# A change to a kernel

A Trainium2 kernel in Tile for eight cores. Each change is traced through the code before it is run; then its result is given, and at the end why.

## The inputs

From the reference program:

~~~python
kernel_name = 'mk_decoder_postln_d1_seqx_r8_91e4fd'
~~~

The reference program's inputs, by name, type and shape, before any split over the cores:

~~~text
x: bfloat16 [64, 64, 256]
ctx_2048: bfloat16 [64, 64, 256]
L0_attn_W_Q: bfloat16 [16, 256, 16]
L0_attn_W_K: bfloat16 [16, 256, 16]
L0_attn_W_V: bfloat16 [16, 256, 16]
L0_attn_W_G: bfloat16 [256, 256]
L0_attn_W_O: bfloat16 [256, 256]
L0_attn_gn_weight: bfloat16 [256]
L0_attn_gn_bias: bfloat16 [256]
L0_xattn_Wq: bfloat16 [256, 256]
L0_xattn_Wk: bfloat16 [64, 256]
L0_xattn_Wv: bfloat16 [64, 256]
L0_xattn_Wfc: bfloat16 [256, 256]
L0_xattn_bfc: bfloat16 [256]
L0_ffn_w1: bfloat16 [1024, 256]
L0_ffn_b1: bfloat16 [1024]
L0_ffn_w2: bfloat16 [256, 1024]
L0_ffn_b2: bfloat16 [256]
~~~

## The kernel

This version passes the check below.

~~~python
from contextlib import ExitStack
import ml_dtypes
import numpy as np
from concourse import bass, mybir
from concourse.libnrt import PhysicalAddress
from concourse.replica_groups import get_dma_mask_from_physical, logical_to_physical_core_id
BF = mybir.dt.bfloat16
FP = mybir.dt.float32
ALU = mybir.AluOpType
ACT = mybir.ActivationFunctionType
AX = mybir.AxisListType
ET = mybir.EngineType
SHIFT = 20.0
CORES = ("core_a", "core_b", "hbm")
def input_shard_spec():
    return {
        "x": (CORES, None, None),
        "ctx_2048": (CORES, None, None),
        "L0_ffn_w1": (CORES, None),
        "L0_ffn_w2": (None, CORES),
    }
def _tables():
    S, d, nh = 64, 16, 16
    half = d // 2
    f = np.float64
    xscale = (np.arange(0, d, 2, dtype=f) + 0.4 * d) / (1.4 * d)
    pos = np.arange(S, dtype=f)
    scale = xscale[None, :] ** (pos[:, None] / 64)
    inv = 1.0 / 10000.0 ** (np.arange(half, dtype=f) / half)
    sinu = pos[:, None] * inv[None, :]
    sin, cos = np.sin(sinu), np.cos(sinu)
    gam = 1.0 - np.exp(np.linspace(np.log(1.0 / 32), np.log(1.0 / 64), nh))
    sgn = np.where(np.arange(d) % 2 == 0, -1.0, 1.0)
    dup = lambda t: np.repeat(t, 2, axis=-1)
    out = np.zeros((128, 4, 2, S))
    for c in range(2):
        for nl in range(8):
            n = c * 8 + nl
            rows = slice(nl * 16, nl * 16 + 16)
            gq = (gam[n] ** pos)[:, None]
            gk = (gam[n] ** (-pos))[:, None]
            out[rows, 0, c] = (dup(cos * scale) * gq).T
            out[rows, 1, c] = (dup(sin * scale) * gq * sgn).T
            out[rows, 2, c] = (dup(cos / scale) * gk).T
            out[rows, 3, c] = (dup(sin / scale) * gk * sgn).T
    return out.reshape(128, 512)
def _consts():
    p = np.arange(128)
    ident = np.eye(128)
    blk = (p[:, None] // 16 == p[None, :] // 16) / 16.0
    causal = (np.arange(64)[None, :] >= (p % 64)[:, None]).astype(float)
    par = (p[:, None] // 16) % 2 == np.arange(2)[None, :]
    quad = (p[:, None] // 8) % 4 == np.arange(4)[None, :]
    pad = np.zeros((128, 2))
    cen = (np.eye(256) - 1.0 / 256).reshape(128, 512)
    return np.concatenate([ident, blk, causal, par, quad, pad, _tables(), cen], axis=1).astype(ml_dtypes.bfloat16)
C_HEAD = 328
C_TAB = 840
C_END = 1352
ORDER = """
msk_::0:0 xt0::0:0 xte0:A:0:0 rl0::0:0 xt1::1:0 rr1:G:0:0 xte1:D:0:0 xpkc0::2:0 rr0:A:0:0 xmkc0::0:0 rl1::0:0
xpks0::3:0 xpkc1::0:0 g0::1:0 ga0::0:0 xmks0::0:0 g1::2:0 ga1::0:0 kka0:G:0:0 xpqs0::3:0 xpqc0::1:0 tbl::0:0
kzm0:G:0:0 kv::2:0 xmkc1::0:0 wvp::0:0 xpks1::0:0 kve:A:0:0 xmqs0::0:0 xpqs1::3:0 xmqc0::0:0 ct1::1:0 s_00::0:0
wvs::0:0 wfr:A:0:0 xmks1::0:0 vt::2:0 s_01::1:0 xmqs1::0:0 vte::0:0 m00::0:0 ct0::0:0 v0::3:0 cte1:A:0:0
xpqc1::2:0 kvd:G:0:0 kka1:G:0:0 cte0:A:0:0 ve0:A:0:0 v1::1:0 ve1:A:0:0 kxp0::0:0 m01::0:0 kzm1:G:0:0 y0::3:0
ysq0::0:0 xmqc1::0:0 s_11::0:0 kxp1::2:0 wop::0:0 kxe0:A:0:0 s_10::1:0 gn0::1:0 m11::0:0 wos1:G:0:0 kxe1:A:0:0
vxp::0:0 gnl0::0:0 oa0::2:0 m10::0:0 y1::1:0 yga0::0:0 gya0::0:0 wos0:G:0:0 vb_::3:0 vbe::0:0 vxe:A:0:0
ysq1::0:0 ob0::0:0 gn1::0:0 ab_::0:0 oa1::3:0 yga1::0:0 lsq01::0:0 lv01::1:0 gnl1::0:0 gya1::0:0 wxp::0:0
ll01::0:0 wxe:D:0:0 ob1::0:0 wfp::1:0 lsq11::0:0 kzp0::0:0 lx01::0:0 xq0::0:0 cc1::0:0 kzp1::0:0 x1ba0::0:0
lv11::2:0 xqe0:D:0:0 t1::0:0 ll11::0:0 xs11::0:0 t2::0:0 wfe:D:0:0 lx11::0:0 t3::0:0 xe_11::0:0 xs01::1:0
t40::0:0 xe_01::0:0 t41::0:0 xq1::2:0 xs00::0:0 xe_00::0:0 x1ba1::0:0 xs10::1:0 xqe1:D:0:0 xe_10::0:0 t5::1:0
xs21::0:0 xe_21::0:0 xv0::3:0 xs20::1:0 t6:D:0:0 xr0::0:0 xv1::0:0 xe_20::0:0 xr1::0:0 fa0::0:0 xs31::0:0
xo0::2:0 xs30::1:0 fb0::1:0 xoe0:D:0:0 xe_31::0:0 xv2::3:0 fc0::0:0 xe_30::0:0 cc2::0:0 xf0::0:0 exo::0:0
xv3::2:0 xr2::0:0 cond0::1:0 lsq02::0:0 lv02::1:0 xr3::0:0 xo1::3:0 fa1::0:0 ll02::0:0 xoe1:D:0:0 fb1::2:0
fc1::0:0 lx02::0:0 xf1::1:0 cond1::3:0 lsq12::0:0 lv12::3:0 ll12::0:0 tbg::0:0 fu02::2:0 fu00::0:0 lx12::0:0
fg00::0:0 fu01::3:0 fg01::0:0 fg02::0:0 fu10::1:0 fu03::0:0 fd00::0:0 fd01::0:0 fd02::0:0 fg03::0:0 x2ba0::0:0
x2ba1::0:0 fg10::0:0 fd03::0:0 ba01::0:0 fu11::3:0 fg11::0:0 fu12::2:0 fu13::0:0 ba00::0:0 fd10::1:0 bp_01::0:0
bn01::0:0 bp_00::0:0 bn00::0:0 ex0::0:0 fg12::0:0 fe10::1:0 fe11::0:0 fg13::0:0 fd11::0:0 fe12::0:0 fe13::0:0
fd12::0:0 tbl3::0:0 ba11::0:0 fd13::0:0 bl1::0:0 ba10::0:0 bn11::0:0 bl0::0:0 bn10::0:0 ex1::0:0
"""
def kernel(tc, ins, outs):
    nc = tc.nc
    V, A, G, PE = nc.vector, nc.scalar, nc.gpsimd, nc.tensor
    groups = [list(range(8))]
    cdram = nc.inline_tensor(_consts(), name="ktab")
    out = outs[0]
    with (
        tc.sbuf_pool(name="sb", bufs=1) as sb,
        tc.psum_pool(name="psc", bufs=1) as psc,
        tc.psum_pool(name="pmm", bufs=1) as pmm,
        tc.manual_schedule(engines={ET.PE, ET.Activation, ET.DVE, ET.Pool, ET.SP}),
    ):
        cur = ["", 0, 0]
        def mm(shape, dt=FP):
            t = pmm.tile(shape, dt, name="mmt", tag=f"mm{cur[1]}")
            if cur[2]:
                flat = t[:].rearrange("p a b -> p (a b)") if len(shape) == 3 else t[:]
                for _ in range(cur[2]):
                    PE.matmul(flat, wz[:, 0:128], wz[:], start=True, stop=True)
            return t
        def sc():
            t = psc.tile([128, 2, 512], FP, name="sct", tag=f"sc{cur[1]}")
            for _ in range(cur[2]):
                PE.matmul(t[:, 0, :], wz[:, 0:128], wz[:], start=True, stop=True)
            return t
        def T(name, shape, dt=BF):
            return sb.tile(shape, dt, name=name)
        def rows2(key):
            return ins[key][:, :].rearrange("(c p) e -> p c e", p=128)
        def heads_src(name):
            return ins["L0_attn_" + name][:, :, :].rearrange("n (p c) d -> p n (c d)", c=2)
        xn = T("xn", [128, 4, 256])
        con = T("con", [128, C_END])
        w1n = T("w1n", [128, 256])
        w2n = T("w2n", [128, 2, 128])
        wk = T("wk", [128, 16, 2, 16])
        wq = T("wq", [128, 16, 2, 16])
        wv = T("wv", [128, 16, 2, 16])
        wg = T("wg", [128, 2, 256])
        cn = T("cn", [128, 4, 256])
        wkv = T("wkv", [128, 256])
        wo = T("wo", [128, 2, 256])
        wxq = T("wxq", [128, 2, 256])
        wfc = T("wfc", [128, 2, 256])
        vrow = T("vrow", [16, 128])
        xsrc = ins["x"][:, :, :].rearrange("b s h -> (b s) h").rearrange("(t p) h -> p t h", p=128)
        flat = "p n c d -> p n (c d)"
        nc.sync.dma_start(out=xn[:, 0:2, :], in_=xsrc[:, 0:2, :])
        nc.scalar.dma_start(out=con[:, 0:C_HEAD], in_=cdram[:, 0:C_HEAD])
        nc.sync.dma_start(out=xn[:, 2:4, :], in_=xsrc[:, 2:4, :])
        A.preload_act_table_set("silu_and_others")
        nc.scalar.dma_start(out=wk[:].rearrange(flat), in_=heads_src("W_K"))
        G.dma_start(out=w1n[:], in_=ins["L0_ffn_w1"][:, :])
        nc.sync.dma_start(out=con[:, C_HEAD:C_TAB], in_=cdram[:, C_HEAD:C_TAB])
        nc.sync.dma_start(out=wq[:].rearrange(flat), in_=heads_src("W_Q"))
        G.dma_start(out=w2n[:], in_=rows2("L0_ffn_w2"))
        nc.sync.dma_start(out=wg[:], in_=ins["L0_attn_W_G"][:, :].rearrange("(p c) e -> p c e", c=2))
        nc.sync.dma_start(out=wv[:].rearrange(flat), in_=heads_src("W_V"))
        nc.sync.dma_start(out=cn[:], in_=ins["ctx_2048"][:, :, :].rearrange("b s h -> (b s) h").rearrange("(t p) h -> p t h", p=128))
        nc.sync.dma_start(out=wkv[0:64, :], in_=ins["L0_xattn_Wk"][:, :])
        nc.sync.dma_start(out=wkv[64:128, :], in_=ins["L0_xattn_Wv"][:, :])
        nc.sync.dma_start(out=con[:, C_TAB:C_END], in_=cdram[:, C_TAB:C_END])
        nc.sync.dma_start(out=wo[:], in_=rows2("L0_attn_W_O"))
        nc.sync.dma_start(out=wxq[:], in_=rows2("L0_xattn_Wq"))
        nc.sync.dma_start(out=wfc[:], in_=ins["L0_xattn_Wfc"][:, :].rearrange("(p c) e -> p c e", c=2))
        for key, lo, n in (("L0_ffn_b1", 0, 8), ("L0_attn_gn_weight", 8, 2), ("L0_attn_gn_bias", 10, 2), ("L0_xattn_bfc", 12, 2), ("L0_ffn_b2", 14, 2)):
            G.dma_start(out=vrow[lo:lo + n, :], in_=ins[key][:].rearrange("(c p) -> c p", p=128))
        ident = con[:, 0:128]
        blk = con[:, 128:256]
        causal = con[:, 256:320]
        tab = con[:, C_HEAD:C_TAB].rearrange("p (k c s) -> p k c s", k=4, c=2)
        cen = con[:, C_TAB:C_END].rearrange("p (c e) -> p c e", c=2)
        wz = T("wz", [128, 512])
        V.memset(wz[:], 0.0)
        ones = T("ones", [128, 128])
        V.memset(ones[:], 1.0 / 256)
        onec = T("onec", [128, 1])
        V.memset(onec[:], 1.0)
        onef = T("onef", [128, 128], FP)
        V.memset(onef[:], 1.0)
        onerow = T("onerow", [1, 128])
        V.memset(onerow[:], 1.0)
        eps = T("eps", [128, 1], FP)
        V.memset(eps[:], 1e-5)
        shf = T("shf", [128, 1], FP)
        V.memset(shf[:], -SHIFT)
        mhalf = T("mhalf", [128, 1], FP)
        V.memset(mhalf[:], -0.5)
        onesb = T("onesb", [128, 128])
        V.memset(onesb[:], 1.0)
        vb = T("vb", [128, 8, 8, 32])
        V.memset(vb[:], 0.0)
        vx = T("vx", [128, 8, 8, 2, 9])
        V.memset(vx[:], 0.0)
        for j in range(2):
            V.memset(vx[64 * j:64 * j + 64, :, :, j, 8:9], 1.0)
        wps = mm([128, 512])
        for _ in range(6):
            PE.matmul(wps[:], wz[:, 0:128], wz[:], start=True, stop=True)
        msk = T("msk", [128, 6], FP)
        par, quad = msk[:, 0:2], msk[:, 2:6]
        ab = T("ab", [128, 2], FP)
        aball = T("aball", [128, 8, 2], FP)
        xT = T("xT", [128, 2, 512])
        cT = T("cT", [128, 2, 512])
        kz = T("kz", [128, 2, 8, 2, 64])
        qc = T("qc", [128, 2, 512])
        qs = T("qs", [128, 2, 512])
        kc = T("kc", [128, 2, 512])
        ks = T("ks", [128, 2, 512])
        kk = T("kk", [128, 2, 512])
        gate = T("gate", [128, 2, 512])
        ret = T("ret", [128, 2, 4, 8, 64])
        gy = T("gy", [128, 2, 512])
        yg = T("yg", [128, 2, 512])
        x1T = T("x1T", [128, 2, 512])
        x1b = T("x1b", [128, 2, 512])
        x2T = T("x2T", [128, 2, 512])
        sq = T("sq", [128, 3, 2, 512])
        rs = T("rs", [128, 3, 2, 512], FP)
        rb = T("rb", [128, 3, 2, 512])
        wvc = T("wvc", [128, 2, 256])
        wow = T("wow", [128, 2, 256])
        wob = T("wob", [128, 2, 256])
        wkvT = T("wkvT", [128, 2, 128])
        wkd = T("wkd", [128, 2, 8, 4, 8])
        wxqT = T("wxqT", [128, 2, 256])
        wfcT = T("wfcT", [128, 2, 256])
        kx = T("kx", [128, 2, 512])
        kzx = T("kzx", [128, 2, 8, 4, 64])
        vecf = T("vecf", [128, 16], FP)
        bfcc = T("bfcc", [128, 2], FP)
        def HS(hf):
            return slice(hf * 256, hf * 256 + 256)
        P = {}
        atoms = {}
        def at(fn, *args):
            atoms[fn.__name__ + "".join(str(a) for a in args)] = lambda: fn(*args)
        def cp(dst, src):
            (V.tensor_copy if cur[0] == "D" else A.copy)(dst, src)
        def proj(w, src, hf):
            ps = mm([128, 2, 256])
            for co in range(2):
                for c in range(2):
                    PE.matmul(ps[:, co, :], w[:, c, co * 128:(co + 1) * 128], src[:, c, HS(hf)], start=(c == 0), stop=(c == 1))
            return ps
        def transp4(src, hf, strided):
            ps = mm([128, 2, 256], BF)
            for tt in range(2):
                s = src[:, 2 * hf + tt, :]
                s = s.rearrange("p (m c) -> p c m", c=2) if strided else s.rearrange("p (c m) -> p c m", c=2)
                for c in range(2):
                    PE.transpose(ps[:, c, tt * 128:(tt + 1) * 128], s[:, c, :], ident)
            return ps
        def msk_():
            V.tensor_copy(msk[:], con[:, 320:326])
        def xt(hf):
            P["xt", hf] = transp4(xn, hf, True)
        def xte(hf):
            cp(xT[:, :, HS(hf)], P["xt", hf][:])
        wkk, wkr, wqq, wqr = (T(n, [128, 2, 256]) for n in ("wkk", "wkr", "wqq", "wqr"))
        def rl(k):
            t, w = ((wkk, wk), (wqq, wq))[k]
            V.tensor_copy(t[:].rearrange("p c (n d) -> p n c d", d=16), w[:])
        def rr(k):
            t, w = ((wkr, wk), (wqr, wq))[k]
            for c in range(2):
                (G.tensor_copy if cur[0] == "G" else A.copy)(
                    t[:, c, :].rearrange("p (n m two) -> p n m two", m=8, two=2),
                    w[:, :, c, :].rearrange("p n (m two) -> p n m two", two=2)[:, :, :, ::-1],
                )
        XP = {"kc": (kc, wkk, 2), "ks": (ks, wkr, 3), "qc": (qc, wqq, 0), "qs": (qs, wqr, 1)}
        def xp(k, hf):
            P[k, hf] = proj(XP[k][1], xT, hf)
        def tabm(k, dst, src, hf):
            V.tensor_tensor(
                dst.rearrange("p c (b s) -> p c b s", s=64),
                src.rearrange("p c (b s) -> p c b s", s=64),
                tab[:, k, :, :].unsqueeze(2).broadcast_to([128, 2, 4, 64]),
                ALU.mult,
            )
        def xm(k, hf):
            tabm(XP[k][2], XP[k][0][:, :, HS(hf)], P[k, hf][:], hf)
        xev = T("xev", [128, 4, 2, 256])
        def xe(k, hf):
            A.copy(xev[:, XP[k][2], :, :], P[k, hf][:])
        def xm2(k, hf):
            tabm(XP[k][2], XP[k][0][:, :, HS(hf)], xev[:, XP[k][2], :, :], hf)
        def kka(hf):
            (G if cur[0] == "G" else V).tensor_tensor(kk[:, :, HS(hf)], kc[:, :, HS(hf)], ks[:, :, HS(hf)], ALU.add)
        def kzm(hf):
            for v in range(2):
                args = (kz[:, :, hf * 4:hf * 4 + 4, v, :], kk[:, :, HS(hf)].rearrange("p c (b s) -> p c b s", s=64), par[:, v:v + 1])
                if cur[0] == "G":
                    G.tensor_scalar(*args, 1.0, ALU.mult, ALU.mult)
                else:
                    V.tensor_scalar(*args, None, ALU.mult)
        def g(hf):
            P["g", hf] = proj(wg, xT, hf)
        def ga(hf):
            A.activation(gate[:, :, HS(hf)], P["g", hf][:], ACT.Silu)
        def tbl():
            P["tab"] = "e"
            A.preload_act_table_set("natural_log_exp_and_others")
        def wvp():
            vm = T("vm", [128, 32], FP)
            V.tensor_reduce(out=vm[:], in_=wv[:].rearrange("p n c d -> p (n c) d"), axis=AX.X, op=ALU.add)
            vm2 = T("vm2", [128, 16, 2])
            V.tensor_scalar(vm2[:].rearrange("p n c -> p (n c)"), vm[:], 1.0 / 16, None, ALU.mult)
            P["vm2"] = vm2
        def wvs():
            G.tensor_tensor(
                wvc[:].rearrange("p c (n d) -> p n c d", d=16), wv[:],
                P["vm2"][:].unsqueeze(3).broadcast_to([128, 16, 2, 16]), ALU.subtract)
        def v(hf):
            pV = mm([128, 4, 128])
            P["v", hf] = pV
            for b in range(4):
                for c in range(2):
                    for u in range(2):
                        PE.matmul(
                            pV[64 * u:64 * u + 64, b, :],
                            xT[:, c, hf * 256 + b * 64:hf * 256 + b * 64 + 64],
                            wvc[:, c, :].rearrange("p (q two d) -> p q two d", two=2, d=16)[:, :, u, :],
                            start=(c == 0), stop=(c == 1),
                        )
        def ve(hf):
            pV = P["v", hf]
            for u in range(2):
                cp(vb[64 * u:64 * u + 64, hf * 4:hf * 4 + 4, :, 16 * u:16 * u + 16], pV[64 * u:64 * u + 64, :, :].rearrange("p b (q d) -> p b q d", d=16))
        def s_(hf, rp):
            ps = sc()
            P["s", hf, rp] = ps
            for b in range(4):
                for c in range(2):
                    tok = slice(hf * 256 + b * 64, hf * 256 + b * 64 + 64)
                    for i, q in enumerate((qc, qs)):
                        for r in (2 * rp, 2 * rp + 1):
                            rows = slice(32 * r, 32 * r + 32)
                            o = ps[:, r % 2, (b * 2 + c) * 64:(b * 2 + c) * 64 + 64]
                            lw = kz[rows, c, hf * 4 + b, :, :].rearrange("p a k -> p (a k)")
                            PE.matmul(o, lw, q[rows, c, tok], start=(i == 0), stop=(i == 1), tile_position=(32 * r, 0))
        def m(hf, rp):
            V.tensor_tensor(
                ret[:, hf, 2 * rp:2 * rp + 2, :, :].rearrange("p r k s -> p (r k) s"),
                P["s", hf, rp][:].rearrange("p r (k s) -> p (r k) s", s=64),
                causal.unsqueeze(1).broadcast_to([128, 16, 64]),
                ALU.mult,
            )
        def y(hf):
            pY = mm([128, 2, 256])
            P["y", hf] = pY
            for rp in range(2):
                for c in range(2):
                    for b in range(4):
                        for r in (2 * rp, 2 * rp + 1):
                            PE.matmul(pY[32 * r:32 * r + 32, c, b * 64:b * 64 + 64], vb[:, hf * 4 + b, c * 4 + r, :], ret[:, hf, r, b * 2 + c, :], start=True, stop=True, tile_position=(0, 32 * r))
        def ysq(hf):
            A.activation(sq[:, 0, :, HS(hf)], P["y", hf][:], ACT.Square)
        def yga(hf):
            V.tensor_tensor(yg[:, :, HS(hf)], P["y", hf][:], gate[:, :, HS(hf)], ALU.mult)
        def gn(hf):
            pv = mm([128, 2, 256])
            P["gn", hf] = pv
            for c in range(2):
                PE.matmul(pv[:, c, :], blk, sq[:, 0, c, HS(hf)], start=True, stop=True)
        def gnl(hf):
            hs = HS(hf)
            A.activation(rs[:, 0, :, hs], P["gn", hf][:], ACT.Ln, bias=eps[:])
            A.activation(rb[:, 0, :, hs], rs[:, 0, :, hs], ACT.Exp, scale=-0.5)
        def gya(hf):
            hs = HS(hf)
            V.tensor_tensor(gy[:, :, hs], yg[:, :, hs], rb[:, 0, :, hs], ALU.mult)
        vecb = T("vecb", [128, 16])
        def vt():
            pt = mm([128, 16], BF)
            P["vt"] = pt
            PE.transpose(pt[:], vrow[:], ident[0:16, 0:16])
        def vte():
            A.copy(vecb[:], P["vt"][:])
            A.copy(vecf[:], vecb[:])
        def vb_():
            pb = mm([128, 1])
            P["vb"] = pb
            for c in range(2):
                PE.matmul(pb[:], ones[:], vecb[:, 12 + c:13 + c], start=(c == 0), stop=(c == 1))
        def vbe():
            V.tensor_tensor(bfcc[:], vecf[:, 12:14], P["vb"][:].broadcast_to([128, 2]), ALU.subtract)
        def wop():
            om = T("om", [128, 2], FP)
            V.tensor_reduce(out=om[:], in_=wo[:], axis=AX.X, op=ALU.add)
            om2 = T("om2", [128, 2], FP)
            V.tensor_scalar(om2[:], om[:], 1.0 / 256, None, ALU.mult)
            P["om2"] = om2
            nb = T("nb", [128, 4], FP)
            P["nb"] = nb
            V.scalar_tensor_tensor(nb[:].rearrange("p (k c) -> p k c", k=2), om[:].unsqueeze(1).broadcast_to([128, 2, 2]), -1.0 / 256, vecf[:, 8:12].rearrange("p (k c) -> p k c", k=2), ALU.mult, ALU.mult)
        def wos(k):
            om2 = P["om2"]
            for c in range(2):
                t = (wow, wob)[k]
                j = 8 + 2 * k + c
                if cur[0] == "G":
                    G.tensor_scalar(t[:, c, :], wo[:, c, :], vecf[:, j:j + 1], P["nb"][:, 2 * k + c:2 * k + c + 1], ALU.mult, ALU.add)
                    continue
                V.tensor_scalar(t[:, c, :], wo[:, c, :], om2[:, c:c + 1], vecf[:, j:j + 1], ALU.subtract, ALU.mult)
        def oa(hf):
            pr = mm([128, 2, 256])
            P["pr", hf] = pr
            for co in range(2):
                cs = slice(co * 128, co * 128 + 128)
                for k, (w, src) in enumerate(((cen, xT), (wob, gate))):
                    for c in range(2):
                        PE.matmul(pr[:, co, :], w[:, c, cs], src[:, c, HS(hf)], start=(k == 0 and c == 0 and co == 0), stop=False)
        def ob(hf):
            pr = P["pr", hf]
            for co in range(2):
                for c in range(2):
                    PE.matmul(pr[:, co, :], wow[:, c, co * 128:co * 128 + 128], gy[:, c, HS(hf)], start=False, stop=(c == 1 and co == 1))
        def lsq(hf, slot):
            A.activation(sq[:, slot, :, HS(hf)], P["pr", hf][:], ACT.Square)
        def lv(hf, slot):
            pv = mm([128, 256])
            P["lv", hf] = pv
            for c in range(2):
                PE.matmul(pv[:], ones[:], sq[:, slot, c, HS(hf)], start=(c == 0), stop=(c == 1))
        def ll(hf, slot):
            hs = HS(hf)
            A.activation(rs[:, slot, 0, hs], P["lv", hf][:], ACT.Ln, bias=eps[:])
            A.activation(rb[:, slot, 0, hs], rs[:, slot, 0, hs], ACT.Exp, scale=-0.5)
        def lx(hf, slot):
            hs = HS(hf)
            dst = (None, x1T, x2T)[slot]
            V.tensor_tensor(dst[:, :, hs], P["pr", hf][:], rb[:, slot, 0:1, hs].broadcast_to([128, 2, 256]), ALU.mult)
        def x1ba(hf):
            for c in range(2):
                G.tensor_scalar(x1b[:, c, HS(hf)], x1T[:, c, HS(hf)], 1.0, bfcc[:, c:c + 1], ALU.mult, ALU.add)
        ve2 = T("ve2", [128, 2, 2], FP)
        rd2 = T("rd2", [128, 2, 2], FP)
        diag = T("diag", [128, 2, 2, 128])
        def tv(hf):
            pv = mm([128, 2])
            P["tv", hf] = pv
            for t in range(2):
                for c in range(2):
                    tok = slice(hf * 256 + t * 128, hf * 256 + t * 128 + 128)
                    PE.matmul(pv[:, t:t + 1], sq[:, 2, c, tok], ones[:, 0:1], start=(c == 0), stop=(c == 1))
        def tve(hf):
            V.tensor_scalar(ve2[:, hf, :], P["tv", hf][:], 1e-5, None, ALU.add)
        def tpw(hf):
            G.tensor_tensor(rd2[:, hf, :], ve2[:, hf, :], mhalf[:].broadcast_to([128, 2]), ALU.pow)
        def tdg(hf):
            for t in range(2):
                V.tensor_scalar(diag[:, hf, t, :], ident, rd2[:, hf, t:t + 1], None, ALU.mult)
        def tb(hf):
            pb = mm([128, 1, 256])
            P["tb", hf] = pb
            PE.matmul(pb[:, 0, :], onesb[:], diag[:, hf, :, :].rearrange("p t k -> p (t k)"), start=True, stop=True)
        def tbe(hf):
            cp(rb[:, 2, 0, HS(hf)], P["tb", hf][:, 0, :])
        def ct(hf):
            P["ct", hf] = transp4(cn, hf, False)
        def cte(hf):
            cp(cT[:, :, HS(hf)], P["ct", hf][:])
        def kv():
            ps = mm([128, 2, 128], BF)
            P["kv"] = ps
            for c in range(2):
                PE.transpose(ps[:, c, :], wkv[:, c * 128:(c + 1) * 128], ident)
        def kve():
            cp(wkvT[:], P["kv"][:])
        def kvd():
            for c in range(2):
                (G.tensor_copy if cur[0] == "G" else A.copy)(wkd[:, c, :, :, :], wkvT[:, c, 0:64].rearrange("p (g d) -> p g d", d=8).unsqueeze(2).broadcast_to([128, 8, 4, 8]))
        def kxp(c):
            ps = mm([128, 512])
            P["kx", c] = ps
            for ci in range(2):
                PE.matmul(ps[:], wkd[:, ci, 4 * c:4 * c + 4, :, :].rearrange("p g j d -> p (g j d)"), cT[:, ci, :], start=(ci == 0), stop=(ci == 1))
        def kxe(c):
            cp(kx[:, c, :], P["kx", c][:])
        def kzp(c):
            for j in range(4):
                G.tensor_scalar(kzx[:, c, :, j, :], kx[:, c, :].rearrange("p (b s) -> p b s", s=64), quad[:, j:j + 1], 1.0, ALU.mult, ALU.mult)
        def vxp():
            ps = mm([128, 8, 64])
            P["vx"] = ps
            for b in range(8):
                for ci in range(2):
                    for j in range(2):
                        PE.matmul(ps[64 * j:64 * j + 64, b, :], cT[:, ci, b * 64:b * 64 + 64], wkvT[:, ci, 64:128], start=(ci == 0), stop=(ci == 1))
        def vxe():
            for j in range(2):
                rows = slice(64 * j, 64 * j + 64)
                cp(vx[rows, :, :, j, 0:8], P["vx"][rows, :, :].rearrange("p b (g d) -> p b g d", d=8))
        def wxp():
            ps = mm([128, 2, 256], BF)
            P["wx"] = ps
            for ci in range(2):
                for co in range(2):
                    PE.transpose(ps[:, ci, co * 128:(co + 1) * 128], wxq[:, co, ci * 128:(ci + 1) * 128], ident)
        def wxe():
            cp(wxqT[:], P["wx"][:])
        wfr_t = T("wfr_t", [128, 2, 256])
        def wfr():
            for e in range(2):
                (G.tensor_copy if cur[0] == "G" else cp)(
                    wfr_t[:, e, :].rearrange("q (p g k) -> q p g k", p=2, k=16),
                    wfc[:, e, :].rearrange("q (g p k) -> q p g k", p=2, k=16),
                )
        def wfp():
            ps = mm([128, 2, 256])
            P["wf"] = ps
            for ci in range(2):
                for e in range(2):
                    PE.matmul(ps[:, ci, :], wfr_t[:, e, ci * 128:(ci + 1) * 128], cen[:, e, :], start=(e == 0), stop=(e == 1))
        def wfe():
            cp(wfcT[:], P["wf"][:])
        wall = T("wall", [128, 8, 512])
        wmine = T("wmine", [128, 512])
        absum = T("absum", [128, 2], FP)
        thr = T("thr", [128, 2], FP)
        nthr = T("nthr", [128, 2], FP)
        wneg = T("wneg", [128, 512])
        wter = T("wter", [128, 512])
        def ab_():
            V.tensor_reduce(out=ab[:, 0:1], in_=w1n[:], axis=AX.X, op=ALU.add, apply_absolute_value=True)
            V.tensor_reduce(out=ab[:, 1:2], in_=w2n[:], axis=AX.XY, op=ALU.add, apply_absolute_value=True)
        def cc1():
            with tc.collective(replica_groups=groups, shared_outs=[aball[:]], sems=1) as cc:
                inc = cc.remote_dma_broadcast_einops(aball[:], ab[:], remote_sem=cc.sems[0], repeat="R p f -> S p R f")
                cc.wait_inc(cc.sems[0], inc, acquire=[aball[:]])
        def t1():
            V.tensor_reduce(out=absum[:], in_=aball[:].rearrange("p r k -> p k r"), axis=AX.X, op=ALU.add)
        def t2():
            P["t2"] = mm([128, 2])
            PE.matmul(P["t2"][:], onef[:], absum[:], start=True, stop=True)
        def t3():
            V.tensor_scalar(thr[:], P["t2"][:], 2.0 ** -18, 0.7, ALU.mult, ALU.mult)
            V.tensor_scalar(nthr[:], thr[:], -1.0, None, ALU.mult)
        def t4(i):
            src = (w1n[:], w2n[:].rearrange("p c f -> p (c f)"))[i]
            sl = slice(256 * i, 256 * i + 256)
            V.tensor_scalar(wneg[:, sl], src, nthr[:, i:i + 1], None, ALU.is_le)
            V.scalar_tensor_tensor(wter[:, sl], src, thr[:, i:i + 1], wneg[:, sl], ALU.is_ge, ALU.subtract)
        def t5():
            pw = mm([128, 512], BF)
            P["t5"] = pw
            for i in range(4):
                PE.transpose(pw[:, i * 128:(i + 1) * 128], wter[:, i * 128:(i + 1) * 128], ident)
        def t6():
            cp(wmine[:], P["t5"][:])
        def cc2():
            with tc.collective(replica_groups=groups, shared_outs=[wall[:]], sems=1) as cc:
                inc = cc.remote_dma_broadcast_einops(wall[:], wmine[:], remote_sem=cc.sems[0], repeat="R p f -> S p R f")
                cc.wait_inc(cc.sems[0], inc, acquire=[wall[:]])
        qT = T("qT", [128, 2, 512])
        pex = T("pex", [128, 4, 4, 512])
        osb = T("osb", [128, 4, 256])
        rec = T("rec", [128, 4, 32], FP)
        oT = T("oT", [128, 2, 512])
        def xq(hf):
            P["xq", hf] = proj(wxqT, x1T, hf)
        def xqe(hf):
            cp(qT[:, :, HS(hf)], P["xq", hf][:])
        def xs(bpi, rp):
            ps = sc()
            P["xs", bpi, rp] = ps
            for b2 in range(2):
                b = bpi * 2 + b2
                for c in range(2):
                    for p in range(2):
                        idx = (b2 * 2 + c) * 2 + p
                        for r in (2 * rp, 2 * rp + 1):
                            rows = slice(32 * r, 32 * r + 32)
                            PE.matmul(
                                ps[:, r % 2, idx * 64:idx * 64 + 64],
                                kzx[rows, c, b, 2 * p:2 * p + 2, :].rearrange("p a k -> p (a k)"),
                                qT[rows, c, b * 64:b * 64 + 64],
                                start=True, stop=True, tile_position=(32 * r, 0),
                            )
        def xe_(bpi, rp):
            A.activation(pex[:, bpi, 2 * rp:2 * rp + 2, :], P["xs", bpi, rp][:], ACT.Exp, bias=shf[:], scale=8.0 ** -0.5)
        def xv(bpi):
            po = mm([128, 2, 8, 2, 9])
            P["xv", bpi] = po
            for rp in range(2):
                for gg in (2 * rp, 2 * rp + 1, 2 * rp + 4, 2 * rp + 5):
                    c, r = gg // 4, gg % 4
                    for b2 in range(2):
                        k = (b2 * 2 + c) * 128
                        PE.matmul(
                            po[:, b2, gg, :, :].rearrange("p a d -> p (a d)"),
                            pex[:, bpi, r, k:k + 128],
                            vx[:, bpi * 2 + b2, gg, :, :].rearrange("p a d -> p (a d)"),
                            start=True, stop=True,
                        )
        def xr(bpi):
            xrm(bpi, P["xv", bpi][:])
        def xrm(bpi, po):
            po3 = po.rearrange("p b g a d -> p (b g a) d")
            V.reciprocal(rec[:, bpi, :].unsqueeze(2), po3[:, :, 8:9])
            V.tensor_tensor(osb[:, bpi, :].rearrange("p (h d) -> p h d", d=8), po3[:, :, 0:8], rec[:, bpi, :].unsqueeze(2).broadcast_to([128, 32, 8]), ALU.mult)
        g1 = T("g1", [128, 2, 64])
        g2 = T("g2", [128, 2, 64])
        flag = T("flag", [1, 2], mybir.dt.int32)
        def fa(hf):
            r2 = rec[:, 2 * hf:2 * hf + 2, :].rearrange("p b h -> p (b h)")
            V.tensor_scalar(g1[:, hf, :], r2, 1e-33, None, ALU.is_ge)
            V.scalar_tensor_tensor(g2[:, hf, :], r2, 1e30, g1[:, hf, :], ALU.is_le, ALU.mult)
        def fb(hf):
            P["fb", hf] = mm([1, 64])
            PE.matmul(P["fb", hf][:], onec[:], g2[:, hf, :], start=True, stop=True)
        def fc(hf):
            V.tensor_reduce(out=flag[:, hf:hf + 1], in_=P["fb", hf][:], axis=AX.X, op=ALU.min)
        att = T("att", [64, 4, 512])
        dif = T("dif", [64, 512], FP)
        mx = T("mx", [64, 8], FP)
        qb = T("qb", [128, 2, 64])
        kb = T("kb", [128, 2, 256])
        vb1 = T("vb1", [128, 8, 18])
        pxb = T("pxb", [128, 4, 256])
        recb = T("recb", [64, 32], FP)
        osbb = T("osbb", [64, 8, 256])
        def cond(hf):
            rv = nc.values_load(flag[:, hf:hf + 1], min_val=0, max_val=256)
            with tc.If(rv < 128, preferred_fallthrough_block=False):
                if P["tab"] != "e":
                    A.preload_act_table_set("natural_log_exp_and_others")
                bs = mm([128, 512])
                with tc.For_i(4 * hf, 4 * hf + 4) as b:
                    V.tensor_copy(qb[:], qT[:, :, bass.ds(b * 64, 64)])
                    V.tensor_copy(kb[:].rearrange("p c (o j k) -> p c o j k", o=1, k=64), kzx[:, :, bass.ds(b, 1), :, :])
                    V.tensor_copy(vb1[:].rearrange("p g (o a d) -> p o g a d", o=1, a=2), vx[:, bass.ds(b, 1), :, :, :])
                    for r in range(4):
                        rows = slice(32 * r, 32 * r + 32)
                        for c in range(2):
                            PE.matmul(bs[0:64, c * 256:c * 256 + 256], qb[rows, c, :], kb[rows, c, :], start=True, stop=True, tile_position=(32 * r, 0))
                        sv = bs[0:64, :].rearrange("p (m k) -> p m k", k=64)
                        V.tensor_reduce(out=mx[:], in_=sv, axis=AX.X, op=ALU.max)
                        V.tensor_tensor(dif[:].rearrange("p (m k) -> p m k", k=64), sv, mx[:].unsqueeze(2).broadcast_to([64, 8, 64]), ALU.subtract)
                        A.activation(att[:, r, :], dif[:], ACT.Exp, scale=8.0 ** -0.5)
                    for r in range(4):
                        for m4 in range(4):
                            PE.matmul(bs[:, m4 * 64:m4 * 64 + 64], att[:, r, m4 * 128:m4 * 128 + 128], ident[0:64, 0:64], start=True, stop=True)
                        V.tensor_copy(pxb[:, r, :], bs[:, 0:256])
                    po = bs[0:64, 0:288].rearrange("p (g a d) -> p g a d", g=8, a=2)
                    for gg in range(8):
                        for p in range(2):
                            k = (gg // 4 * 2 + p) * 64
                            PE.matmul(po[:, gg, p, :], pxb[:, gg % 4, k:k + 64], vb1[:, gg, :], start=True, stop=True)
                    po3 = po.rearrange("p g q (h d) -> p (g q h) d", d=9)
                    V.reciprocal(recb[:].unsqueeze(2), po3[:, :, 8:9])
                    V.tensor_tensor(osbb[:, bass.ds(b, 1), :].rearrange("p o (h d) -> p (o h) d", d=8), po3[:, :, 0:8], recb[:].unsqueeze(2).broadcast_to([64, 32, 8]), ALU.mult)
                for p in range(2):
                    V.tensor_copy(
                        osb[64 * p:64 * p + 64, 2 * hf:2 * hf + 2, :].rearrange("q t (b g k) -> q (t b) g k", b=2, k=16),
                        osbb[:, 4 * hf:4 * hf + 4, :].rearrange("q b (g p k) -> q b p g k", p=2, k=16)[:, :, p, :, :],
                    )
                bo = bs[:].rearrange("p (c t) -> p c t", c=2)
                for t in range(4):
                    PE.matmul(bo[:, :, t * 64:t * 64 + 64], osb[:, hf * 2 + t // 2, (t % 2) * 128:(t % 2) * 128 + 128], ident, start=True, stop=True)
                V.tensor_copy(oT[:, :, HS(hf)], bo)
                xfm(hf, P["pr", hf][:])
                if P["tab"] != "e":
                    A.preload_act_table_set("gelu_and_others")
        def xo(hf):
            pt = mm([128, 2, 256], BF)
            P["xo", hf] = pt
            for bp in range(2):
                for b2 in range(2):
                    t0 = bp * 128 + b2 * 64
                    PE.transpose(pt[:, :, t0:t0 + 64], osb[:, hf * 2 + bp, b2 * 128:(b2 + 1) * 128], ident)
        def xoe(hf):
            cp(oT[:, :, HS(hf)], P["xo", hf][:])
        def xf(hf):
            hs = HS(hf)
            pr = mm([128, 2, 256])
            P["pr", hf] = pr
            xfm(hf, pr[:])
        def xfm(hf, pr):
            hs = HS(hf)
            for co in range(2):
                cs = slice(co * 128, co * 128 + 128)
                PE.matmul(pr[:, co, :], ident, x1b[:, co, hs], start=True, stop=False)
                for c in range(2):
                    PE.matmul(pr[:, co, :], wfcT[:, c, cs], oT[:, c, hs], start=False, stop=(c == 1))
        hT = T("hT", [128, 8, 512])
        every = [T("every0", [128, 8, 512]), T("every1", [128, 8, 256]), T("every2", [128, 8, 256])]
        def tbg():
            P["tab"] = "g"
            A.preload_act_table_set("gelu_and_others")
        def fu(hf, q):
            ps = mm([128, 2, 256])
            P["fu", hf, q] = ps
            for i in range(2):
                for c in range(2):
                    PE.matmul(ps[:, i, :], wall[:, 2 * q + i, c * 128:(c + 1) * 128], x2T[:, c, HS(hf)], start=(c == 0), stop=(c == 1))
        def fg(hf, q):
            for i in range(2):
                f = 2 * q + i
                A.activation(hT[:, f, HS(hf)], P["fu", hf, q][:, i, :], ACT.Gelu, bias=vecf[:, f:f + 1])
        def tsel(t, hf, i):
            return t[:, HS(hf)].rearrange("p (t two) -> p t two", two=2)[:, :, i]
        x2b = T("x2b", [128, 2, 512])
        def x2ba(hf):
            for c in range(2):
                G.tensor_scalar(x2b[:, c, HS(hf)], x2T[:, c, HS(hf)], 1.0, vecf[:, 14 + c:15 + c], ALU.mult, ALU.add)
        def fdm(hf, i, f):
            o = P["pf", hf, i]
            if f == 7:
                for c in range(2):
                    PE.matmul(o[:, c * 128:(c + 1) * 128], tsel(x2b[:, c, :], hf, i), ident, start=False, stop=False)
            PE.matmul(o, tsel(hT[:, f, :], hf, i), wall[:, f, 256:512], start=(f == 0), stop=(f == 7))
        def fd(hf, q):
            if q == 0:
                t = sc()
                for i in range(2 - hf):
                    P["pf", hf, i] = t[:, i, 0:256]
            for f in (2 * q, 2 * q + 1):
                for i in range(2 - hf):
                    fdm(hf, i, f)
        def fe(hf, q):
            if q == 0:
                P["pf", hf, 1] = mm([128, 512])[:, 0:256]
            for f in (2 * q, 2 * q + 1):
                fdm(hf, 1, f)
        mine = T("mine", [128, 2, 2, 256])
        st = T("st", [128, 2, 2, 6], FP)
        mv = T("mv", [128, 2, 2, 2], FP)
        ve3 = T("ve3", [128, 2, 2], FP)
        rd3 = T("rd3", [128, 2, 2], FP)
        def ba(hf, i):
            V.bn_stats(st[:, hf, i, :], P["pf", hf, i])
            V.bn_aggr(mv[:, hf, i, :], st[:, hf, i, :])
            if hf == 0:
                V.tensor_scalar(ve3[:, hf, i:i + 1], mv[:, hf, i, 1:2], 1e-5, None, ALU.add)
        rl3 = T("rl3", [128, 2], FP)
        def tbl3():
            A.preload_act_table_set("natural_log_exp_and_others")
        def bl(i):
            A.activation(rl3[:, i:i + 1], mv[:, 1, i, 1:2], ACT.Ln, bias=eps[:])
            A.activation(rd3[:, 1, i:i + 1], rl3[:, i:i + 1], ACT.Exp, scale=-0.5)
        def bp_(hf, i):
            G.tensor_tensor(rd3[:, hf, i:i + 1], ve3[:, hf, i:i + 1], mhalf[:], ALU.pow)
        def bn(hf, i):
            V.tensor_scalar(mine[:, hf, i, :], P["pf", hf, i], mv[:, hf, i, 0:1], rd3[:, hf, i:i + 1], ALU.subtract, ALU.mult)
        outv = out[:, :, :].rearrange("b s d -> (b s) d").rearrange("(r h p i) d -> h p r (i d)", r=8, h=2, p=128)
        stack = ExitStack()
        def exo():
            P["cc"] = stack.enter_context(tc.collective(replica_groups=groups, shared_outs=[e[:] for e in every], sems=3))
        def ex(hf):
            cc = P["cc"]
            pieces = ((0, slice(0, 512)),) if hf == 0 else ((1, slice(0, 256)), (2, slice(256, 512)))
            for arm in tc.SwitchCoreId([ET.Pool, ET.SP], n=128):
                rank = arm.logical % 8
                phys = [logical_to_physical_core_id(arm.logical - rank + r, arm.node_id_4) for r in range(8)]
                target = PhysicalAddress.from_phys(phys[0], node_id=arm.node_id_4)
                for sem, cols in pieces:
                    cc.remote_dma(
                        every[sem][:, rank, :],
                        mine[:, hf, :, :].rearrange("p i d -> p (i d)")[:, cols],
                        remote_sem=cc.sems[sem],
                        pid=target.pnc,
                        routing_id=target.rid,
                        dma_engine_mask=get_dma_mask_from_physical(arm.pa.phys, phys[0]),
                    )
                if rank == 0:
                    inc = sum(bin(get_dma_mask_from_physical(p, phys[0])).count("1") for p in phys)
                    for sem, cols in pieces:
                        cc.wait_inc(cc.sems[sem], inc, acquire=[every[sem][:]])
                        nc.sync.dma_start(out=outv[hf][:, :, cols], in_=every[sem][:])
            if hf:
                stack.close()
        for fn in (msk_, tbl, wvp, vt, vte, vb_, vbe, wop, wvs, kv, kve, kvd, vxp, vxe, wxp, wxe, wfr, wfp, wfe, ab_, cc1, t1, t2, t3, t5, t6, cc2, exo, tbg, tbl3):
            at(fn)
        for i in range(2):
            at(bl, i)
        for hf in range(2):
            for fn in (xt, xte, rl, rr, kka, kzm, g, ga, v, ve, y, ysq, yga, gn, gnl, gya, oa, ob, x1ba, tv, tve, tpw, tdg, tb, tbe, ct, cte, kxp, kxe, kzp, t4, xq, xqe, fa, fb, fc, cond, xo, xoe, xf, x2ba, ex, wos):
                at(fn, hf)
            for k in XP:
                for fn in (xp, xm, xe, xm2):
                    at(fn, k, hf)
            for k in range(2):
                for fn in (s_, m, ba, bp_, bn):
                    at(fn, hf, k)
            for k in (1, 2):
                for fn in (lsq, lv, ll, lx):
                    at(fn, hf, k)
            for q in range(4):
                for fn in (fu, fg, fd, fe):
                    at(fn, hf, q)
        for bpi in range(4):
            for fn in (xv, xr):
                at(fn, bpi)
            for rp in range(2):
                at(xs, bpi, rp)
                at(xe_, bpi, rp)
        for item in ORDER.split():
            name, eng, slot, warm = item.split(":")
            cur[:] = eng, int(slot), int(warm)
            atoms[name]()
~~~

## The check

Each version is built for the chip and then run in the instruction-level simulator with its race detector on. The run must end, and the outputs must be finite and agree with the reference within bounds. A version can fail by a data race, a semaphore race, a deadlock, NaN or inf, wrong values, a read of memory that it has not written, or a refusal by the build. The simulator fills memory that was never written with NaN and refuses most reads of bytes that still belong to an earlier tile. Tile gives a tile its slot at its first write; tiles of one tag take their slots in the order in which the code first writes them, while other ready work may be reordered; a deadlock over slots is found when the kernel is built. The race detector takes semaphore waits and drains, with what follows from them, as order. Queue order serves between TensorE's matmuls and transposes, except in the row-tile case below; on another engine it does not order a compute instruction's write after an earlier compute instruction's read, whatever the distance. It also counts as data races, when nothing orders them, two engines on one PSUM bank and 32-partition quadrant, reads included; two matmuls from different row tiles of one tiling mode into one bank and quadrant; and two Pool instructions in which different Q7 cores both read or both write the same 16 partitions, the cores being counted from each operand's start partition. A wait on an engine's compute instruction covers its earlier compute instructions. Most reads of SBUF or PSUM bytes last written under another tensor's name are refused, padding included.

## Change 1, to the kernel above

~~~diff
--- before.py
+++ after.py
@@ -58,25 +58,26 @@
 C_TAB = 840
 C_END = 1352
 ORDER = """
-msk_::0:0 xt0::0:0 xte0:A:0:0 rl0::0:0 xt1::1:0 rr1:G:0:0 xte1:D:0:0 xpkc0::2:0 rr0:A:0:0 xmkc0::0:0 rl1::0:0
-xpks0::3:0 xpkc1::0:0 g0::1:0 ga0::0:0 xmks0::0:0 g1::2:0 ga1::0:0 kka0:G:0:0 xpqs0::3:0 xpqc0::1:0 tbl::0:0
-kzm0:G:0:0 kv::2:0 xmkc1::0:0 wvp::0:0 xpks1::0:0 kve:A:0:0 xmqs0::0:0 xpqs1::3:0 xmqc0::0:0 ct1::1:0 s_00::0:0
-wvs::0:0 wfr:A:0:0 xmks1::0:0 vt::2:0 s_01::1:0 xmqs1::0:0 vte::0:0 m00::0:0 ct0::0:0 v0::3:0 cte1:A:0:0
-xpqc1::2:0 kvd:G:0:0 kka1:G:0:0 cte0:A:0:0 ve0:A:0:0 v1::1:0 ve1:A:0:0 kxp0::0:0 m01::0:0 kzm1:G:0:0 y0::3:0
-ysq0::0:0 xmqc1::0:0 s_11::0:0 kxp1::2:0 wop::0:0 kxe0:A:0:0 s_10::1:0 gn0::1:0 m11::0:0 wos1:G:0:0 kxe1:A:0:0
-vxp::0:0 gnl0::0:0 oa0::2:0 m10::0:0 y1::1:0 yga0::0:0 gya0::0:0 wos0:G:0:0 vb_::3:0 vbe::0:0 vxe:A:0:0
-ysq1::0:0 ob0::0:0 gn1::0:0 ab_::0:0 oa1::3:0 yga1::0:0 lsq01::0:0 lv01::1:0 gnl1::0:0 gya1::0:0 wxp::0:0
-ll01::0:0 wxe:D:0:0 ob1::0:0 wfp::1:0 lsq11::0:0 kzp0::0:0 lx01::0:0 xq0::0:0 cc1::0:0 kzp1::0:0 x1ba0::0:0
-lv11::2:0 xqe0:D:0:0 t1::0:0 ll11::0:0 xs11::0:0 t2::0:0 wfe:D:0:0 lx11::0:0 t3::0:0 xe_11::0:0 xs01::1:0
-t40::0:0 xe_01::0:0 t41::0:0 xq1::2:0 xs00::0:0 xe_00::0:0 x1ba1::0:0 xs10::1:0 xqe1:D:0:0 xe_10::0:0 t5::1:0
-xs21::0:0 xe_21::0:0 xv0::3:0 xs20::1:0 t6:D:0:0 xr0::0:0 xv1::0:0 xe_20::0:0 xr1::0:0 fa0::0:0 xs31::0:0
-xo0::2:0 xs30::1:0 fb0::1:0 xoe0:D:0:0 xe_31::0:0 xv2::3:0 fc0::0:0 xe_30::0:0 cc2::0:0 xf0::0:0 exo::0:0
-xv3::2:0 xr2::0:0 cond0::1:0 lsq02::0:0 lv02::1:0 xr3::0:0 xo1::3:0 fa1::0:0 ll02::0:0 xoe1:D:0:0 fb1::2:0
-fc1::0:0 lx02::0:0 xf1::1:0 cond1::3:0 lsq12::0:0 lv12::3:0 ll12::0:0 tbg::0:0 fu02::2:0 fu00::0:0 lx12::0:0
-fg00::0:0 fu01::3:0 fg01::0:0 fg02::0:0 fu10::1:0 fu03::0:0 fd00::0:0 fd01::0:0 fd02::0:0 fg03::0:0 x2ba0::0:0
-x2ba1::0:0 fg10::0:0 fd03::0:0 ba01::0:0 fu11::3:0 fg11::0:0 fu12::2:0 fu13::0:0 ba00::0:0 fd10::1:0 bp_01::0:0
-bn01::0:0 bp_00::0:0 bn00::0:0 ex0::0:0 fg12::0:0 fe10::1:0 fe11::0:0 fg13::0:0 fd11::0:0 fe12::0:0 fe13::0:0
-fd12::0:0 tbl3::0:0 ba11::0:0 fd13::0:0 bl1::0:0 ba10::0:0 bn11::0:0 bl0::0:0 bn10::0:0 ex1::0:0
+xt0::0:0 xt1::1:0 msk_::0:0 rl0::0:0 rr0:A:0:0 xte0:D:0:0 ab_::0:0 cc1::0:0 xpkc0::2:0 xmkc0::0:0 rl1::0:0
+xpks0::3:0 xmks0::0:0 kka0:G:0:0 xte1:A:0:0 g1::0:0 xpkc1::1:0 xmkc1::0:0 kzm0:G:0:0 rr1:A:0:0 xpqs0::2:0
+xmqs0::0:0 vt::3:0 ga1::0:0 g0::0:0 vte::0:0 xpqc0::1:0 ga0::0:0 xpqs1::3:0 wvp::0:0 wvs::0:0 xmqc0::0:0
+xmqs1::0:0 xpks1::2:0 xmks1::0:0 tbl::0:0 kv::0:0 kve:A:0:0 s_00::0:0 kvd:G:0:0 s_01::1:0 wfr:A:0:0 ct1::1:0
+ct0::3:0 kka1:G:0:0 v0::0:0 m01::0:0 cte1:A:0:0 cte0:A:0:0 v1::2:0 xpqc1::1:0 ve0:A:0:0 ve1:A:0:0 m00::0:0
+kxp1::3:0 y0::0:0 xmqc1::0:0 kzm1:G:0:0 s_10::1:0 s_11::0:0 wop::0:0 yga0::0:0 wos1:G:0:0 ysq0::0:0 gn0::1:0
+kxe1:A:0:0 wos0:G:0:0 m11::0:0 wxp::2:0 gnl0::0:0 gya0::0:0 kxp0::3:0 oa0::0:0 ob0::0:0 kxe0:A:0:0 m10::0:0
+vb_::1:0 wxe:A:0:0 t1::0:0 y1::3:0 lsq01::0:0 vbe::0:0 yga1::0:0 t2::2:0 lv01::1:0 ysq1::0:0 gn1::3:0 t3::0:0
+ll01::0:0 t41::0:0 lx01::0:0 gnl1::0:0 oa1::2:0 xq0::1:0 kzp0::0:0 kzp1::0:0 gya1::0:0 xqe0:A:0:0 ob1::0:0
+lsq11::0:0 xs01::0:0 xe_01::0:0 vxp::0:0 lv11::3:0 t40::0:0 vxe:D:0:0 ll11::0:0 x1ba0::0:0 lx11::0:0 xs10::1:0
+t5::1:0 xs00::0:0 x1ba1::0:0 wfp::0:0 t6:D:0:0 xe_00::0:0 xq1::3:0 xqe1:D:0:0 xe_10::0:0 xs11::0:0 xe_11::0:0
+xv0::2:0 wfe:D:0:0 xs20::1:0 xs21::0:0 xe_20::0:0 xv1::1:0 xr0::0:0 xr1::0:0 xe_21::0:0 xs31::1:0 xo0::3:0
+fa0::0:0 xoe0:D:0:0 xe_31::0:0 xs30::0:0 fb0::0:0 xv2::2:0 xe_30::0:0 xf0::1:0 cc2::0:0 exo::0:0 xv3::3:0
+fc0::0:0 cond0::0:0 xr2::0:0 lsq02::0:0 xr3::0:0 tv0::0:0 tve0::0:0 xo1::2:0 tpw0::0:0 fa1::0:0 fb1::3:0
+fc1::0:0 tdg0::0:0 tb0::0:0 tbg::0:0 xoe1:A:0:0 xf1::3:0 cond1::2:0 lsq12::0:0 tbe0:D:0:0 lx02::0:0 fu00::2:0
+fg00::0:0 tv1::0:0 tve1::0:0 fu01::1:0 fu02::0:0 fg01::0:0 x2ba0::0:0 tpw1::0:0 fg02::0:0 fd00::1:0 tdg1::0:0
+tb1::2:0 tbe1:D:0:0 fu03::1:0 fd01::0:0 fg03::0:0 fd02::0:0 fd03::0:0 lx12::0:0 fu10::0:0 x2ba1::0:0 fg10::0:0
+fu11::2:0 fu12::3:0 fe10::1:0 fg11::0:0 fg12::0:0 fu13::0:0 fd10::0:0 fe11::0:0 fg13::0:0 ba00::0:0 bp_00::0:0
+fd11::0:0 ba01::0:0 bn00::0:0 fd12::0:0 fd13::0:0 bp_01::0:0 bn01::0:0 tbl3::0:0 ba10::0:0 fe12::0:0 fe13::0:0
+bl0::0:0 ba11::0:0 bl1::0:0 ex0::0:0 bn10::0:0 bn11::0:0 ex1::0:0
 """
 def kernel(tc, ins, outs):
     nc = tc.nc
@@ -309,15 +310,16 @@
             for u in range(2):
                 cp(vb[64 * u:64 * u + 64, hf * 4:hf * 4 + 4, :, 16 * u:16 * u + 16], pV[64 * u:64 * u + 64, :, :].rearrange("p b (q d) -> p b q d", d=16))
         def s_(hf, rp):
-            ps = sc()
-            P["s", hf, rp] = ps
+            P["s", hf, rp] = sc()
+            if not rp:
+                return
             for b in range(4):
                 for c in range(2):
                     tok = slice(hf * 256 + b * 64, hf * 256 + b * 64 + 64)
                     for i, q in enumerate((qc, qs)):
-                        for r in (2 * rp, 2 * rp + 1):
+                        for r in range(4):
                             rows = slice(32 * r, 32 * r + 32)
-                            o = ps[:, r % 2, (b * 2 + c) * 64:(b * 2 + c) * 64 + 64]
+                            o = P["s", hf, r // 2][:, r % 2, (b * 2 + c) * 64:(b * 2 + c) * 64 + 64]
                             lw = kz[rows, c, hf * 4 + b, :, :].rearrange("p a k -> p (a k)")
                             PE.matmul(o, lw, q[rows, c, tok], start=(i == 0), stop=(i == 1), tile_position=(32 * r, 0))
         def m(hf, rp):
@@ -543,38 +545,40 @@
             P["xq", hf] = proj(wxqT, x1T, hf)
         def xqe(hf):
             cp(qT[:, :, HS(hf)], P["xq", hf][:])
-        def xs(bpi, rp):
+        def xs(bpi, b2):
             ps = sc()
-            P["xs", bpi, rp] = ps
-            for b2 in range(2):
-                b = bpi * 2 + b2
-                for c in range(2):
-                    for p in range(2):
-                        idx = (b2 * 2 + c) * 2 + p
-                        for r in (2 * rp, 2 * rp + 1):
-                            rows = slice(32 * r, 32 * r + 32)
-                            PE.matmul(
-                                ps[:, r % 2, idx * 64:idx * 64 + 64],
-                                kzx[rows, c, b, 2 * p:2 * p + 2, :].rearrange("p a k -> p (a k)"),
-                                qT[rows, c, b * 64:b * 64 + 64],
-                                start=True, stop=True, tile_position=(32 * r, 0),
-                            )
-        def xe_(bpi, rp):
-            A.activation(pex[:, bpi, 2 * rp:2 * rp + 2, :], P["xs", bpi, rp][:], ACT.Exp, bias=shf[:], scale=8.0 ** -0.5)
+            P["xs", bpi, b2] = ps
+            b = bpi * 2 + b2
+            for c in range(2):
+                for p in range(2):
+                    for r in (0, 2, 1, 3):
+                        rows = slice(32 * r, 32 * r + 32)
+                        k = ((r % 2) * 4 + c * 2 + p) * 64
+                        PE.matmul(
+                            ps[:, r // 2, k:k + 64],
+                            kzx[rows, c, b, 2 * p:2 * p + 2, :].rearrange("p a k -> p (a k)"),
+                            qT[rows, c, b * 64:b * 64 + 64],
+                            start=True, stop=True, tile_position=(32 * r, 0),
+                        )
+        def xe_(bpi, b2):
+            A.activation(
+                pex[:, bpi, :, b2 * 256:b2 * 256 + 256],
+                P["xs", bpi, b2][:].rearrange("p t (r k) -> p (t r) k", r=2),
+                ACT.Exp, bias=shf[:], scale=8.0 ** -0.5,
+            )
         def xv(bpi):
             po = mm([128, 2, 8, 2, 9])
             P["xv", bpi] = po
-            for rp in range(2):
-                for gg in (2 * rp, 2 * rp + 1, 2 * rp + 4, 2 * rp + 5):
+            for b2 in range(2):
+                for gg in range(8):
                     c, r = gg // 4, gg % 4
-                    for b2 in range(2):
-                        k = (b2 * 2 + c) * 128
-                        PE.matmul(
-                            po[:, b2, gg, :, :].rearrange("p a d -> p (a d)"),
-                            pex[:, bpi, r, k:k + 128],
-                            vx[:, bpi * 2 + b2, gg, :, :].rearrange("p a d -> p (a d)"),
-                            start=True, stop=True,
-                        )
+                    k = (b2 * 2 + c) * 128
+                    PE.matmul(
+                        po[:, b2, gg, :, :].rearrange("p a d -> p (a d)"),
+                        pex[:, bpi, r, k:k + 128],
+                        vx[:, bpi * 2 + b2, gg, :, :].rearrange("p a d -> p (a d)"),
+                        start=True, stop=True,
+                    )
         def xr(bpi):
             xrm(bpi, P["xv", bpi][:])
         def xrm(bpi, po):
@@ -688,7 +692,7 @@
                 G.tensor_scalar(x2b[:, c, HS(hf)], x2T[:, c, HS(hf)], 1.0, vecf[:, 14 + c:15 + c], ALU.mult, ALU.add)
         def fdm(hf, i, f):
             o = P["pf", hf, i]
-            if f == 7:
+            if f == 1:
                 for c in range(2):
                     PE.matmul(o[:, c * 128:(c + 1) * 128], tsel(x2b[:, c, :], hf, i), ident, start=False, stop=False)
             PE.matmul(o, tsel(hT[:, f, :], hf, i), wall[:, f, 256:512], start=(f == 0), stop=(f == 7))
~~~

### Trace

1. The diff, in order.
 - `ORDER` is rewritten. `cc1` moves near the front. `tv`/`tve`/`tpw`/`tdg`/`tb`/`tbe` replace `lv`/`ll` for slot 2. The `mm0..3` and `sc0/1` slots are reassigned.
 - `s_`: rp=0 only creates its `sc` tile; rp=1 issues the matmuls of all four row tiles into both tiles.
 - `xs`: the second index becomes the batch half `b2`. All four row tiles write one `sc` tile, in bank `r // 2`, columns `k = ((r % 2) * 4 + c * 2 + p) * 64`.
 - `xe_`: exponentiates one tile into `pex[:, bpi, :, b2*256:b2*256+256]`.
 - `xv`: loops `b2` outermost, then `gg`.
 - `fdm`: the `x2b` residual moves from f == 7 to f == 1.

2. `ORDER`, tile slots. Does any tag get a new tile before the last access of the old one?
 - First trips: mm0 holds `xt0`, read by `xte0`, then `g1` (read by `ga1`), then `g0` (read by `ga0`), then `kv` (`kve`), `v0` (`ve0`), `y0` (`yga0`, `ysq0`), `oa0`. Each reader stands before the next writer.
 - Middle: mm2 holds `t2` (`t3`), then `oa1`, read until `lx11`, then `xv0` after it. mm3 holds `y1` (`yga1`, `ysq1`), `gn1` (`gnl1`), `lv11` (`ll11`), `xq1` (`xqe1`), `xo0` (`xoe0`), `xv3` (`xr3`), `fb1` (`fc1`), `xf1` until `lx12`, then `fu12`.
 - Last: mm1 holds `xf0` until `lx02`, then `fu01`, `fu03`, then `fe10` after `fg03`. sc1 goes to `fd00` after `xe_31`; sc0 goes to `fd10` after `xe_30`.
 - No cycle over slots shows.

3. `ORDER`, data. Is anything read before it is written?
 - `t1` follows `cc1`; `t3` precedes `t41` and `t40`; both precede `t5`.
 - `wxe` precedes `xq0`. `kzp0` and `kzp1` precede `xs01`. `vxe` and `xe_01`, `xe_00` precede `xv0`. `xqe1` precedes `xs20`, the first user of batch 4. `xs10` and `xs11` use batches 2 and 3, which lie in tokens 128 to 255, covered by `xqe0`.
 - `vbe` precedes `x1ba0`; `wfe` precedes `xf0`. `msk_` precedes `kzm0`.
 - These close.

4. The `tv` chain. `tv` writes `[128, 2]` in PSUM from `sq[:, 2, ...]`, written by `lsq02`/`lsq12`. `tve` evacuates on the Vector engine into SBUF `ve2`, so Pool's `tpw` touches no PSUM. `tdg` scales `ident` by `rd2`, `tb` broadcasts through `onesb`, and `tbe` fills `rb[:, 2, 0, HS(hf)]`, read by `lx`. For hf=0 the order is `lsq02, tv0, tve0, tpw0, tdg0, tb0, tbe0, lx02`. Operands are legal and written first.

5. `s_`. `P["s", hf, 0]` gets no write at its own atom, since warm is 0; its first write is r=0 inside `s_(hf, 1)`. Destinations: r=0 tile rp0 bank 0, r=1 tile rp0 bank 1, r=2 tile rp1 bank 0, r=3 tile rp1 bank 1. Do two row tiles meet in a bank? The line `P["s", hf, r // 2][:, r % 2, ...]` gives four distinct banks, one per row tile. For hf=1 the tiles take sc1 and sc0, freed by `m01` and `m00`, both earlier in `ORDER`. In each output, i=0 starts and i=1 accumulates from the same row tile. Sound.

6. `xs`. The tile is `[128, 2, 512]` fp32, so index 1 picks a whole 2 KiB bank. Trip c=0, p=0:
 - r=0: `ps[:, 0, 0:64]`, `tile_position=(0, 0)`.
 - r=2: `ps[:, 1, 0:64]`, position (64, 0).
 - r=1: k = (1*4)*64 = 256, `ps[:, 0, 256:320]`, position (32, 0).
 - r=3: `ps[:, 1, 256:320]`, position (96, 0).
 
 Last trip c=1, p=1: r=0 writes bank 0 columns 192 to 255, and r=1 writes bank 0 columns 448 to 511.

7. Does r=0 share a bank and quadrant with r=1? The stationary operand `kzx[rows, c, b, 2*p:2*p+2, :]` has 2*64 = 128 columns, so each output covers 128 partitions, all four quadrants. Both write bank 0. The columns are disjoint, but the Trainium skill's PSUM page says different row tiles may not access one bank at the same time, that software must synchronize them, and that two such writes into one bank and quadrant raise a collision, or silently wrong sums.

8. Does anything order them? Between r=0 and r=1 stands only the r=2 matmul on the same queue. No other engine reads `ps` in between; `xe_` comes after all sixteen matmuls. The order `(0, 2, 1, 3)` separates the pair by one instruction but adds no wait. Queue order does not serve across row tiles, and the Trainium skill's TensorE page states that matmuls in distinct row groups run concurrently. Tile gives a same-engine TensorE pair queue order only. The removed text put r = 2rp in bank 0 and 2rp+1 in bank 1, one row tile per bank; that separation has gone. The same holds for r=2 and r=3 in bank 1. The suspicion stands on every schedule, first at `xs01`.

9. `xe_` and `xv` indices. `"p t (r k) -> p (t r) k"` gives index 2*(r//2) + r%2 = r, with k = c*128 + p*64 within 256; `pex` columns become b2*256 + c*128 + p*64, and `xv` reads `(b2*2 + c)*128`. They match. `xv` uses full-height contractions with no row tiling.

10. `fdm`. At f == 1 the f == 0 matmul has already started the bank, and `x2ba0` precedes `fd00`, while `x2ba1` precedes `fe10` and `fd10`. The sum is unchanged and the stop stays at f == 7. It closes.

11. Weighing. Slots, indices and the `tv` chain hold; no build refusal or deadlock shows on the printed lines. The `xs` matmuls of row tiles 0 and 1 into bank 0, and 2 and 3 into bank 1, have no ordering on any schedule and are the listed PSUM race. The forecast is a data race reported at the first `xs`.

Verdict before the run: it fails with a data race (chance of passing: 4 in 100).

### Result

The version failed with a data race.

~~~text
concourse.bass_interp.WorkerRaceCondition: Worker process crashed during simulation: 1 (exit code 1), 3 (exit code 1), 8 (exit code 1)
Worker 1 raised bass_rust.PsumBankConflict: PSUM bank conflict (core 0): PE WRITE(sct_711) and the earlier PE WRITE(sct_711) both use PSUM bank 0, partitions 0-31, and nothing orders them: the earlier instruction is PE instruction #669 and engine PE is only synchronized with PE instructions through #659. PSUM collision: two Tensor Engine matmuls from different row tiles (stationary operands at SBUF partitions 0 and 32, tiling mode 32x128) write the same PSUM bank quadrant (partitions 0-127 and 0-127) without ordering. The PE array runs different row tiles of one tiling mode concurrently; on tr [cut]
Prior Instruction I-712 :  PE Matmult wait:S[Activation_88]>=31 out=[dt.float32@sct_711_set:[[1024, 128], [1, 64]]] in=[dt.bfloat16@qT_222_set+64:[[1024, 32], [1, 64]], dt.bfloat16@kzx_202_set+256:[[4096, 32], [1, 128]]] start_tensor_calc=True stop_tensor_calc=True tile_size=(32, 128) tile_position=(0, 0) ldweights=False  layer=timed_kernel
Current Instruction I-714 :  PE Matmult out=[dt.float32@sct_711_set+256:[[1024, 128], [1, 64]]] in=[dt.bfloat16@qT_222_set+32832:[[1024, 32], [1, 64]], dt.bfloat16@kzx_202_set+131328:[[4096, 32], [1, 128]]] start_tensor_calc=True stop_tensor_calc=True tile_size=(32, 128) tile_position=(32, 0) ldweights=False  layer=timed_kernel
Prior Instruction Traceback:
File "kernel.py", line 787, in kernel
atoms[name]()
File "kernel.py", line 219, in <lambda>
atoms[fn.__name__ + "".join(str(a) for a in args)] = lambda: fn(*args)
File "kernel.py", line 557, in xs
PE.matmul(
~~~

## Trying a fix

Steps 7 and 8 found it: I-712 and I-714 are row tiles 0 and 1 (tile_position (0, 0) and (32, 0)) of the first `xs` tile, sct_711, offset 256 being `k`. Two banks can hold only two unordered row tiles, so `xs` and `xe_` must split by row pair again.

~~~diff
--- before.py
+++ after.py
@@ -546,23 +546,24 @@
         def xqe(hf):
             cp(qT[:, :, HS(hf)], P["xq", hf][:])
-        def xs(bpi, b2):
+        def xs(bpi, rp):
             ps = sc()
-            P["xs", bpi, b2] = ps
-            b = bpi * 2 + b2
-            for c in range(2):
-                for p in range(2):
-                    for r in (0, 2, 1, 3):
-                        rows = slice(32 * r, 32 * r + 32)
-                        k = ((r % 2) * 4 + c * 2 + p) * 64
-                        PE.matmul(
-                            ps[:, r // 2, k:k + 64],
-                            kzx[rows, c, b, 2 * p:2 * p + 2, :].rearrange("p a k -> p (a k)"),
-                            qT[rows, c, b * 64:b * 64 + 64],
-                            start=True, stop=True, tile_position=(32 * r, 0),
-                        )
-        def xe_(bpi, b2):
+            P["xs", bpi, rp] = ps
+            for b2 in range(2):
+                b = bpi * 2 + b2
+                for c in range(2):
+                    for p in range(2):
+                        k = ((b2 * 2 + c) * 2 + p) * 64
+                        for r in (2 * rp, 2 * rp + 1):
+                            rows = slice(32 * r, 32 * r + 32)
+                            PE.matmul(
+                                ps[:, r % 2, k:k + 64],
+                                kzx[rows, c, b, 2 * p:2 * p + 2, :].rearrange("p a k -> p (a k)"),
+                                qT[rows, c, b * 64:b * 64 + 64],
+                                start=True, stop=True, tile_position=(32 * r, 0),
+                            )
+        def xe_(bpi, rp):
             A.activation(
-                pex[:, bpi, :, b2 * 256:b2 * 256 + 256],
-                P["xs", bpi, b2][:].rearrange("p t (r k) -> p (t r) k", r=2),
+                pex[:, bpi, 2 * rp:2 * rp + 2, :],
+                P["xs", bpi, rp][:],
                 ACT.Exp, bias=shf[:], scale=8.0 ** -0.5,
             )
~~~

Each `xs` tile now holds one row tile per bank, and a later tile in its slot waits for `xe_`. `pex` keeps its layout, so the new `xv` reads the same columns, after both exponentials in `ORDER`. Slots and PSUM total are unchanged, and `xs20` still follows `xqe1`. The remaining risk is a fault hidden behind the first, in the `tv` chain, the early `cc1` or `cond1` after `tbg`; none shows on the printed lines, so a pass is likely. Chance of passing: 87 in 100.

The patched version passed the check.

The pass confirms that a bank per row tile removes the collision. The patch cures the fault and adds no wait. "Must split by row pair again" is too strong: `s_` keeps four row tiles apart by using both `sc` tiles. Given up are the batch halves in `xs` and `xe_`; `xv` keeps its new loop, but its b2=0 half now needs both exponentials. The patched version was not run on a chip.

## Why change 1 failed

The deciding rule is in the Trainium skill's PSUM page and in the check: matmuls of different row tiles of one tiling mode may not write one bank and quadrant unsynchronized, and queue order does not serve there. Before the change, `ps[:, r % 2, ...]` with `for r in (2 * rp, 2 * rp + 1)` protected these lines with a bank for each row tile. A chip would be harmed: the page measured error 1004 at four or more fp32 columns per matmul, and these have 64.

The trace in hindsight. The forecast was right. Steps 7 and 8 decided it, and the run confirmed `xs01` as the first place. The patched version keeps the new `ORDER`, the four-row `s_`, the `tv` chain, the `fdm` move and the new loop order of `xv`, so the closures in steps 2, 3, 4, 5 and 10 held under the check. Step 9's index match was not run in a passing version, because the patch removes the layout that `xe_` wrote from; the `pex` columns that `xv` reads are the same in both.

To carry over. When a change regroups row-tiled matmuls, list the bank for each `tile_position` row and confirm that no two row tiles of one tiling mode share a bank and quadrant without a wait or an explicit drain; disjoint columns or an interleaved issue order do not separate them.
